# A change to a kernel

A Trainium2 kernel in raw Bass. Each change is traced through the code before it is run; then its result is given, and at the end why.

## The inputs

From the reference program:

~~~python
kernel_name = 'mk_sandwich_d1_jaxref_r4_2db92d'
_drawn_inputs = setup_inputs
def setup_inputs(seed: int=0):
    np.random.seed(seed)
    _w = jnp.asarray
    def _L0_attn_setup():
        import jax, jax.numpy as jnp
        import numpy as np
        DIM = 256
        EPS = 1e-05
        def _layernorm(x, w, b):
            mu = jnp.mean(x, axis=-1, keepdims=True)
            var = jnp.mean(jnp.square(x - mu), axis=-1, keepdims=True)
            return (x - mu) * jax.lax.rsqrt(var + EPS) * w + b
        key = jax.random.key(seed)
        ks = jax.random.split(key, 7)
        C = DIM
        x = jax.random.normal(ks[0], (4, 1024, C), dtype=jnp.float32)
        norm_w = jnp.ones((C,), dtype=jnp.float32)
        norm_b = jnp.zeros((C,), dtype=jnp.float32)
        s = 1.0 / np.sqrt(C)
        qkv_w = jax.random.uniform(ks[1], (3 * C, C), dtype=jnp.float32, minval=-s, maxval=s)
        qkv_b = jax.random.uniform(ks[2], (3 * C,), dtype=jnp.float32, minval=-s, maxval=s)
        proj_w = jax.random.uniform(ks[3], (C, C), dtype=jnp.float32, minval=-s, maxval=s)
        proj_b = jax.random.uniform(ks[4], (C,), dtype=jnp.float32, minval=-s, maxval=s)
        return {'x': x, 'norm_w': norm_w, 'norm_b': norm_b, 'qkv_w': qkv_w, 'qkv_b': qkv_b, 'proj_w': proj_w, 'proj_b': proj_b}
    _L0_attn_in = _L0_attn_setup()
    def _L0_ffn_setup():
        import jax, jax.numpy as jnp
        import numpy as np
        B, M, D = (4, 512, 256)
        N, P = (64, 32)
        key = jax.random.key(seed)
        k1, k2, k3, k4 = jax.random.split(key, 4)
        x = jax.random.normal(k1, (B, M, D), dtype=jnp.float32)
        phi = jax.random.normal(k2, (D, N, P), dtype=jnp.float32) * (1.0 / np.sqrt(D))
        W = jax.random.normal(k3, (N, D, D), dtype=jnp.float32) * (1.0 / np.sqrt(D))
        b = jax.random.normal(k4, (N, D), dtype=jnp.float32) * 0.01
        return {'x': x, 'phi': phi, 'W': W, 'b': b}
    _L0_ffn_in = _L0_ffn_setup()
    _d = {'L0_attn_x': _L0_attn_in['x'], 'L0_attn_norm_w': _L0_attn_in['norm_w'], 'L0_attn_norm_b': _L0_attn_in['norm_b'], 'L0_attn_qkv_w': _L0_attn_in['qkv_w'], 'L0_attn_qkv_b': _L0_attn_in['qkv_b'], 'L0_attn_proj_w': _L0_attn_in['proj_w'], 'L0_attn_proj_b': _L0_attn_in['proj_b'], 'L0_ffn_phi': _L0_ffn_in['phi'], 'L0_ffn_W': _L0_ffn_in['W'], 'L0_ffn_b': _L0_ffn_in['b']}
    _x0 = _d['L0_attn_x']
    _d['L0_attn_x'] = jax.random.normal(jax.random.fold_in(jax.random.key(seed), 1), (2, 2048, 256), dtype=_x0.dtype)
    del _x0
    return _d
def setup_inputs(seed=0):
    import zlib
    import numpy as np
    out = dict(_drawn_inputs(seed))
    spreads = {'L0_attn_norm_w': (1.0, 0.2), 'L0_attn_norm_b': (0.0, 0.1)}
    factors = {'L0_attn_proj_b': 8.0, 'L0_ffn_b': 8.0}
    for name, (base, spread) in spreads.items():
        noise = np.random.default_rng([zlib.crc32(name.encode()), seed]).standard_normal(out[name].shape)
        drawn = base * np.exp(spread * noise) if base else spread * noise
        out[name] = jnp.asarray(drawn.astype(out[name].dtype))
    for name, factor in factors.items():
        out[name] = (out[name] * factor).astype(out[name].dtype)
    return out
~~~

## The kernel

This version passes the check below. Parts that the changes do not touch are left out, as marked.

~~~python
import math
from contextlib import ExitStack
import concourse.bass as bass
from concourse import mybir
F32 = mybir.dt.float32
F16 = mybir.dt.float16
I32 = mybir.dt.int32
# ... lines 8 to 13 stand in the diff
S_SCALE = 2.0 ** 12
E_LOG = 14 * math.log(2.0)
TOP_EXP = 13
class Arena:
    def __init__(self, tensor, words):
        self.tensor, self.words, self.at = tensor, words, 0
    def take(self, words, dtype=F32, rows=P):
        assert self.at + words <= self.words, (self.at, words, self.words)
        view = self.tensor[0:rows, self.at:self.at + words]
        self.at += words
        return view if dtype == F32 else view.bitcast(dtype)
PASSED = []
def wait_apart(eng, sem, value):
    eng.wait_ge(sem, value)
    eng.sem_inc(PASSED[0], 1)
class Count:
    def __init__(self, eng, sem):
        self.eng, self.sem, self.base, self.n = eng, sem, 0, 0
    def add(self, ins):
        ins.then_inc(self.sem, 1)
        self.n += 1
        return ins
    def wait(self):
        self.eng.wait_ge(self.sem, self.base + self.n)
    def wait_apart(self):
        wait_apart(self.eng, self.sem, self.base + self.n)
# ... lines 40 to 46 left out
def build(nc, x, norm_w, norm_b, qkv_w, qkv_b, proj_wT, proj_b, phi, ffn_w, ffn_bT, out):
    B, T, C = x.shape
    N, D, _ = ffn_w.shape
    NP = phi.shape[1] * phi.shape[2]
    Q = phi.shape[2]
    NJ = T // P
    K = C // P
    KS = 3 * K
    NB = NP // 512
    NT = NP // P
    TB = 512 // P
    EP = P // Q
    GJ = 4
    XG = B * NJ // GJ
    NG = NJ // GJ
    assert (B, K, TB) == (2, 2, 4)
    x_v = x.rearrange("b (p j) c -> p b j c", j=NJ)
# ... lines 64 to 69 stand in the diff
            return ctx.enter_context(nc.sbuf_tensor(name, shape, dt))
        def sem(name):
            return ctx.enter_context(nc.semaphore(name))
        xres = sb("xres", [P, B, NJ, C])
        phs = sb("phs", [P, 2, K, NP], F16)
        xT1 = sb("xT1", [P, 2, K, T], F16)
        ident = sb("ident", [P, P])
        ones = sb("ones", [1, P])
        tcount = sb("tcount", [1, 1])
        epst = sb("epst", [P, 4])
        A_sb = sb("A_sb", [P, B, K, C])
        abc = sb("abc", [P, B, C])
        bT = sb("bT", [P, K, N])
# ... lines 83 to 92 left out
        yf = r_y[:, :].rearrange("p (b t c) -> p b t c", b=B, t=NT)
# ... lines 94 to 115 left out
        a = Arena(r_1, 6144)
        phf = a.take(K * NP).rearrange("p (k n) -> p k n", k=K)
        junk = a.take(KS * C).rearrange("p (s c) -> p s c", s=KS)
        a = Arena(r_2, 6656)
        Wt = a.take(4096).rearrange("p (w n k e) -> p w n k e", w=2, n=EP, k=K)
        xT = a.take(1024).rearrange("p (w c) -> p w c", w=2)
        xd = a.take(GJ * C).rearrange("p (j c) -> p j c", j=GJ)
        xbuf = sb("xbuf", [P, 4, C + 1])
        a = Arena(r_1, 6144)
        sF = a.take(2048).rearrange("p (w s n) -> p w s n", w=2, s=B)
        shl = a.take(2048, F16).rearrange("p (w h s n) -> p w h s n", w=2, h=2, s=B)
        dS = a.take(1024).rearrange("p (w n) -> p w n", w=2)
# ... lines 128 to 134 stand in the diff
        a = Arena(r_2, 6656)
        eT = a.take(2048, F16).rearrange("p (w h m) -> p w h m", w=4, h=2)
        c1 = a.take(512).rearrange("p (w c) -> p w c", w=2)
        u = a.take(512).rearrange("p (w c) -> p w c", w=2)
        fo = a.take(512).rearrange("p (w c) -> p w c", w=2)
        fz = a.take(512).rearrange("p (w c) -> p w c", w=2)
        sm = Arena(small, 480)
        bcol, qbc = sm.take(KS), sm.take(KS)
        mvx = sm.take(64).rearrange("p (b j s) -> p b j s", b=B, j=NJ)
        rx = sm.take(96).rearrange("p (s b j) -> p s b j", s=3, b=B)
        mvy = sm.take(16).rearrange("p (i s) -> p i s", s=2)
# ... lines 146 to 155 left out
        ymx = sm.take(NT)
# ... lines 157 to 163 left out
        bk = [ctx.enter_context(nc.psum_tensor(f"bk{i}", [P, 512], F32)) for i in range(4)]
        par_loaded, rows_loaded = sem("par_loaded"), sem("rows_loaded")
# ... lines 166 to 168 left out
        pool_const = sem("pool_const")
# ... lines 170 to 179 left out
        A_done, A_evac = sem("A_done"), sem("A_evac")
        abc_done, abc_ready = sem("abc_done"), sem("abc_ready")
        gmax_in, gmax_out = sem("gmax_in"), sem("gmax_out")
        phi_split = sem("phi_split")
        hT_done, hT_evac = sem("hT_done"), sem("hT_evac")
        y_done, y_read = sem("y_done"), sem("y_read")
        nx_ready, x1_ready, x1a_ready = sem("nx_ready"), sem("x1_ready"), sem("x1a_ready")
        mvy_ready, ry_ready, mv2_ready = sem("mvy_ready"), sem("ry_ready"), sem("mv2_ready")
        r3_ready, x3_ready, x3h_ready, x3l_ready = sem("r3_ready"), sem("x3_ready"), sem("x3h_ready"), sem("x3l_ready")
        xd_ready, x3T_done, x3Th_ready, x3Tl_ready = sem("xd_ready"), sem("x3T_done"), sem("x3Th_ready"), sem("x3Tl_ready")
        d_done, s_ready, d_copied, s_split, slots_used = (
# ... lines 191 to 197 stand in the diff
        eT_done, eTh_ready, eTl_ready, comb_done = (
            sem("eT_done"), sem("eTh_ready"), sem("eTl_ready"), sem("comb_done"))
        c1_ready, u_ready, fin_ready = sem("c1_ready"), sem("u_ready"), sem("fin_ready")
# ... lines 201 to 207 stand in the diff
        def _(sp):
            def load_x(g):
                b, j = g * GJ // NJ, g * GJ % NJ
                sp.dma_start(xres[:, b, j:j + GJ, :], x_v[:, b, j:j + GJ, :]).then_inc(x_loaded[g], 16)
            load_x(0)
            load_x(1)
            sp.dma_start(w_raw, qkv_w.rearrange("(s p) c -> p s c", p=P)).then_inc(par_loaded, 16)
            sp.dma_start(wbc, norm_w.rearrange("(o c) -> o c", o=1).broadcast_to([P, C])).then_inc(par_loaded, 16)
            sp.dma_start(bbc, norm_b.rearrange("(o c) -> o c", o=1).broadcast_to([P, C])).then_inc(par_loaded, 16)
            sp.dma_start(qbc, qkv_b).then_inc(par_loaded, 16)
            sp.dma_start(wpT, proj_wT.rearrange("(k p) e -> p k e", p=P)).then_inc(par_loaded, 16)
            for g in range(2, XG):
                load_x(g)
# ... lines 221 to 235 stand in the diff
            for i in range(2):
                sp.wait_ge(d_stored[i], 16 * (NB * NJ // 2 + 1))
# ... lines 238 to 245 stand in the diff
                sp.dma_start(out_v[:, b, bass.ds(j, 1), :].rearrange("p j c -> p (j c)"),
                             fo[:, w, :]).then_inc(out_stored[w], 16)
            with sp.Fori(0, NJ - 1) as j:
                sp.wait_ge(m0_ready, j + 1)
                sp.dma_start(dB, d_dram[bass.ds(j + 1, 1)].rearrange("j p n -> p (j n)")).then_inc(dB_loaded, 16)
                store(1, j, 2 * j + 1)
                store(0, j, 2 * j + 2)
            store(1, NJ - 1, 2 * NJ - 1)
            store(0, NJ - 1, 2 * NJ)
            for i in range(2):
                sp.wait_ge(out_stored[i], 16 * (NJ + 1))
        @block.gpsimd
        def _(pool):
            own = Count(pool, pool_own)
            pool.sem_inc(fin_ready, 2)
            own.add(nc.gpsimd.memset(ident[:, :], 0.0))
# ... lines 262 to 265 left out
            own.wait()
            nc.gpsimd.affine_select(out=ident[:, :], in_=ident[:, :], compare_op=ALU.not_equal, fill=1.0,
                                    base=0, pattern=[[-1, P]], channel_multiplier=1).then_inc(pool_const, 1)
            def rsqrt(o, v):
                n = v.shape[1]
                return nc.gpsimd.tensor_tensor(o, v, epst[:, 0:1].broadcast_to([P, n]), ALU.pow)
            for g in range(XG):
# ... lines 273 to 278 left out
                own.wait()
                own.add(nc.gpsimd.tensor_scalar(e2, e1, EPS, 0.0, ALU.mult, ALU.add))
                own.wait()
                own.add(nc.gpsimd.tensor_tensor(e2, e2, v, ALU.add))
                own.wait()
                rsqrt(rx[:, 1, b, j:j + GJ], e2).then_inc(rstd_x, 1)
                if g % 2 == 1:
                    t8 = slice(j - GJ, j + GJ)
                    own.add(rsqrt(rx[:, 0, b, t8], ve[:, 0:8]))
                    own.wait()
                    own.add(nc.gpsimd.tensor_tensor(rx[:, 2, b, t8], mvx[:, b, t8, 0], rx[:, 0, b, t8], ALU.mult))
                    own.wait()
                    nc.gpsimd.tensor_scalar(rx[:, 2, b, t8], rx[:, 2, b, t8], -1.0, 0.0,
                                            ALU.mult, ALU.add).then_inc(nx_ready, 1)
                if g == 1:
                    pool.wait_ge(par_loaded, 16 * N_PAR)
                    nc.gpsimd.tensor_tensor(w_aug[:, :, 0:C], w_raw, wbc.unsqueeze(1).broadcast_to([P, KS, C]),
# ... lines 296 to 298 left out
            nc.gpsimd.partition_all_reduce(gm[:, 0:1], pm[:, 0:1], P, bass.bass_isa.ReduceOp.max).then_inc(gmax_out, 1)
            def bias_row(g):
                pool.wait_ge(x1_ready, g + 1)
                for b in range(B):
                    if g == 0:
                        pool.wait_ge(abc_ready, b + 1)
                    ins = nc.gpsimd.tensor_tensor(x1a[:, g % 2, :, b, :], x1a[:, g % 2, :, b, :],
                                                  abc[:, b:b + 1, :].broadcast_to([P, GJ, C]), ALU.add)
                ins.then_inc(x1a_ready, 1)
            def norm_terms(mv, r, n, scale):
                own.wait()
                own.add(nc.gpsimd.tensor_scalar(ve[:, 0:8], mv[:, :, 1], EPS, scale ** -2, ALU.add, ALU.mult))
                own.wait()
                own.add(rsqrt(r, ve[:, 0:8]))
                own.wait()
                own.add(nc.gpsimd.tensor_tensor(n, mv[:, :, 0], r, ALU.mult))
                own.wait()
# ... lines 316 to 341 left out
            nc.gpsimd.partition_all_reduce(gm[:, 1:2], pm[:, 1:2], P, bass.bass_isa.ReduceOp.max).then_inc(gmax_out, 1)
            pool.wait_ge(gmax_in, 3)
            def finish(b, j, seq, n):
# ... lines 345 to 347 left out
                own.add(nc.gpsimd.tensor_tensor(t[:, 0:1], zz[:, w, bass.ds(j, 1), 0], zz[:, w, bass.ds(j, 1), 1], ALU.add))
                own.wait()
                own.add(nc.gpsimd.tensor_tensor(t[:, 1:2], t[:, 0:1], epst[:, 2:3], ALU.pow))
                own.wait()
                own.add(nc.gpsimd.tensor_tensor(t[:, 2:3], t[:, 1:2], isg[:, 1:2], ALU.mult))
                own.wait()
                own.add(nc.gpsimd.tensor_tensor(t[:, 3:4], t[:, 2:3], mvC[:, w, 1:2], ALU.mult))
                own.wait()
# ... lines 356 to 358 left out
                own.wait()
                own.add(rsqrt(t[:, 4:5], t[:, 3:4]))
                own.wait()
                own.add(nc.gpsimd.tensor_tensor(t[:, 5:6], t[:, 4:5], t[:, 2:3], ALU.mult))
                own.wait()
                own.add(nc.gpsimd.tensor_tensor(t[:, 6:7], t[:, 5:6], mvC[:, w, 0:1], ALU.mult))
                own.wait()
                own.add(nc.gpsimd.tensor_tensor(t[:, 7:8], ny[:, bass.ds(2 * j + b, 1)], t[:, 6:7], ALU.subtract))
                own.wait_apart()
                own.add(nc.gpsimd.tensor_scalar(fz[:, w, :], u[:, w, :], t[:, 5:6], t[:, 7:8], ALU.mult, ALU.add))
                own.wait()
                wait_apart(pool, out_stored[w], 16 * n + 16)
                nc.gpsimd.tensor_tensor(fo[:, w, :], fz[:, w, :],
                                        xres[:, b, bass.ds(j, 1), :].rearrange("p j c -> p (j c)"),
                                        ALU.add).then_inc(fin_ready, 1)
            finish(1, 0, 0, 0)
            with pool.Fori(1, NJ) as j:
                own.enter(j - 1, 22)
                finish(0, j - 1, 2 * j - 1, j - 1)
                finish(1, j, 2 * j, j)
                own.leave(NJ - 1)
            finish(0, NJ - 1, 2 * NJ - 1, NJ - 1)
        @block.scalar
        def _(act):
            act.dma_start(pb_row, proj_b.rearrange("(o c) -> o c", o=1)).then_inc(rows_loaded, 16)
            act.dma_start(bT[:, :, :], ffn_bT.rearrange("(k p) n -> p k n", p=P)).then_inc(rows_loaded, 16)
# ... lines 385 to 390 stand in the diff
            copy(U, bk[2][:, :].rearrange("p (k c) -> p k c", k=K)).then_inc(wprod_evac, 1)
            copy(g_row, bk[3][0:1, 0:C + 1]).then_inc(wprod_evac, 1)
            copy(u_row, psL[0:1, 1536:1536 + C]).then_inc(wprod_evac, 1)
            def x1(g, half):
                if half == 0:
                    act.wait_ge(nx_ready, 3 + g // 2)
                    if g >= 2:
                        act.wait_ge(y_read, GJ * (g - 1))
                for jj in (2 * half, 2 * half + 1):
                    for b in range(B):
                        t = g * GJ + jj
# ... lines 402 to 405 left out
            for b in range(B):
                act.wait_ge(xh_used, NJ * (b + 1))
                copy(S_sb[:, b, 0, :], psL[:, 2 * b * 512:2 * b * 512 + C + 1]).then_inc(S_evac, 1)
                copy(S_sb[:, b, 1, P:], psL[:, (2 * b + 1) * 512:(2 * b + 1) * 512 + P + 1]).then_inc(S_evac, 1)
                act.wait_ge(crow_done, b + 1)
                copy(S_sb[:, b, 1, 0:P], bk[2][:, b * P:(b + 1) * P]).then_inc(crow_evac, 1)
                copy(c_row[:, b * C:(b + 1) * C], bk[3][0:1, b * C:(b + 1) * C]).then_inc(crow_evac, 1)
                act.wait_ge(R_done, b + 1)
                copy(R[:, b], bk[0][:, :].rearrange("p (k c) -> p k c", k=K)).then_inc(R_evac, 1)
                copy(r_row[:, b * C:(b + 1) * C], bk[1][0:1, b * C:(b + 1) * C]).then_inc(R_evac, 1)
                act.wait_ge(arow_done, b + 1)
                arow = psL[0:1, 1024:1024 + C] if b else bk[2][0:1, C:2 * C]
                copy(a_row[:, b * C:(b + 1) * C], arow, scale=1.0 / math.sqrt(C)).then_inc(arow_evac, 1)
                act.wait_ge(A_done, b + 1)
                copy(A_sb[:, b], psL[:, b * 512:(b + 1) * 512].rearrange("p (k c) -> p k c", k=K),
                     scale=1.0 / math.sqrt(C)).then_inc(A_evac, 1)
                act.wait_ge(abc_done, b + 1)
                copy(abc[:, b, :], bk[1][:, b * C:(b + 1) * C]).then_inc(abc_ready, 1)
                if b == 0:
                    x1(0, 0)
                    x1(0, 1)
            def dispatch(nb, j):
                act.wait_ge(d_done, nb * NJ + (j + 1))
                act.wait_ge(s_split, nb * NJ + (j + 1))
                for s in range(B):
                    ins = nc.scalar.activation(sF[:, j % 2, s, :], bk[j % 2][:, :], ACT.Sigmoid, scale=kap[:, s:s + 1])
                ins.then_inc(s_ready, 1)
                act.wait_ge(d_stored[j % 2], nb * (8 * NJ) + (16 * (j // 2) + 16))
                copy(dS[:, j % 2, :], bk[j % 2][:, :]).then_inc(d_copied, 1)
# ... lines 435 to 447 stand in the diff
                    act.wait_ge(y_done, t - 1)
                copy(xT[:, t % 2, :], bk[0 if t < 2 * GJ and t % 2 else 2][:, :]).then_inc(hT_evac, 1)
            def x3_hiT(t):
                act.wait_ge(x3T_done, t + 1)
                pv = bk[2 + t % 2][:, :].rearrange("p (w k t) -> p w k t", w=2, k=K)
                copy(xT1[:, 0, :, t * P:(t + 1) * P], pv[:, 0])
                copy(xdT[:, 0, :, t * P:(t + 1) * P], pv[:, 1]).then_inc(x3Th_ready, 1)
            def x3_float(g, half):
                if half == 0:
                    act.wait_ge(r3_ready, g + 1)
                    if g:
# ... lines 459 to 464 left out
            def x3_hi(g):
                act.wait_ge(x3_ready, 2 * g + 2)
                for b in range(B):
                    ins = copy(x3n[:, b, g * GJ:(g + 1) * GJ, 0, :], x3f[:, :, b, :])
# ... lines 469 to 521 left out
            with act.Fori(1, NB) as nb:
                block_act(nb)
            def y_hi(i):
                b, h = y_lots[i]
                t4 = slice(4 * h, 4 * h + 4)
                nc.scalar.activation(yhl[:, b, t4, 0, :], yf[:, b, t4, :], ACT.Identity,
                                     scale=sg[:, 1:2]).then_inc(yh_ready, 1)
            def hi(m, gq):
                act.wait_ge(eT_done, m + 1)
                act.wait_ge(comb_done, m + 1)
                copy(eT[:, gq, 0, :], bk[gq % 2][:, :]).then_inc(eTh_ready, 1)
            def expo(b, j, half):
                src, dst = (psL, E1) if b else (l0, E0)
                w = 1 - b
                nc.scalar.activation(dst[:, 1024 * half:1024 * half + 1024], src[:, 1024 * half:1024 * half + 1024],
                                     ACT.Exp, bias=ebias[:, w:w + 1], scale=kap[:, 0:1],
                                     accum_out=zz[:, w, bass.ds(j, 1), half]).then_inc(
                                         E1_ready if b else E0_ready, 1)
            def c1_copy(b, seq, m_end):
                act.wait_ge(comb_done, m_end + 4)
                act.wait_ge(u_ready, seq + 1)
                copy(c1[:, 1 - b, :], bk[3 - b][:, 256:512]).then_inc(c1_ready, 1)
# ... lines 544 to 548 left out
                hi(8 * j + 2, 2)
                expo(0, j, 1)
                c1_copy(0, 2 * j - 1, 8 * j)
                hi(8 * j + 3, 3)
            def comb_act(j):
                hi(8 * j - 4, 0)
                hi(8 * j - 3, 1)
                c1_copy(1, 2 * j - 2, 8 * j - 4)
                hi(8 * j - 2, 2)
                act.wait_ge(m1_ready, j + 1)
                expo(1, j, 0)
                hi(8 * j - 1, 3)
# ... lines 561 to 580 stand in the diff
            hi(2, 2)
            y_hi(3)
            hi(3, 3)
            y_hi(4)
            hi(4, 0)
            y_hi(5)
            act.wait_ge(m1_ready, 2)
            expo(1, 1, 0)
            hi(5, 1)
            c1_copy(1, 0, 4)
            y_hi(6)
            hi(6, 2)
# ... lines 593 to 597 left out
                comb_act(j)
            hi(8 * NJ - 4, 0)
            hi(8 * NJ - 3, 1)
            c1_copy(1, 2 * NJ - 2, 8 * NJ - 4)
            hi(8 * NJ - 2, 2)
            hi(8 * NJ - 1, 3)
            c1_copy(0, 2 * NJ - 1, 8 * NJ)
        @block.vector
        def _(dve):
            own = Count(dve, dve_own)
            V = nc.vector
            dve.sem_inc(s_split, 2)
# ... lines 610 to 615 stand in the diff
            own.add(V.memset(xbuf[:, :, C:C + 1], 1.0))
            def stats(g):
                b, j = g * GJ // NJ, g * GJ % NJ
                dve.wait_ge(x_loaded[g], 16)
                if g >= 2:
                    dve.wait_ge(stats_x, g - 1)
                for i in range(GJ):
                    own.add(V.bn_stats(stat[:, g % 2, i, :], xres[:, b, j + i, :]))
                own.wait()
                for i in range(GJ):
                    ins = V.bn_aggr(mvx[:, b, j + i, :], stat[:, g % 2, i, :])
                ins.then_inc(stats_x, 1)
            stats(0)
            for g in range(XG):
                if g + 1 < XG:
                    stats(g + 1)
                if g == 1:
                    dve.wait_ge(par_loaded, 16 * N_PAR)
                    for s in range(KS):
                        own.add(V.tensor_tensor_reduce(junk[:, s, :], w_raw[:, s, :], bbc, 1.0, 0.0, ALU.mult, ALU.add,
                                                       bcol[:, s:s + 1]))
                    own.wait()
                    V.tensor_tensor(w_aug[:, :, C], bcol, qbc, ALU.add).then_inc(wbias_ready, 1)
                b, j = g * GJ // NJ, g * GJ % NJ
                dve.wait_ge(rstd_x, g + 1)
                if g == 0:
                    own.wait()
                for i in range(GJ):
# ... lines 644 to 646 left out
                    V.tensor_scalar(xbuf[:, t % 4, 0:C], xres[:, b, j + i, :], mvx[:, b, j + i, 0:1],
                                    rx[:, 1, b, j + i:j + i + 1], ALU.subtract, ALU.mult).then_inc(xh_ready, 1)
            def pow2_scale(i):
                c = slice(i, i + 1)
                own.add(V.tensor_scalar(gm[:, c], gm[:, c], 2.0 ** -100, None, ALU.max))
                own.wait()
                own.add(V.tensor_scalar(gm[:, c].bitcast(I32), gm[:, c].bitcast(I32), 0x7F800000, None, ALU.bitwise_and))
                own.wait()
                own.add(V.tensor_scalar(isg[:, c], gm[:, c], 2.0 ** -TOP_EXP, None, ALU.mult))
                own.wait()
                own.add(V.reciprocal(sg[:, c], isg[:, c]))
                own.wait()
            def xhat(t):
                if t >= 2:
                    dve.wait_ge(hT_done, t - 1)
                for b in range(B):
                    ins = V.tensor_scalar(xbuf[:, 2 * (t % 2) + b, 0:C], xres[:, b, t, :],
# ... lines 664 to 669 left out
            V.tensor_reduce(pm[:, 0:1], phf.rearrange("p k n -> p (k n)"), AX_X, ALU.max,
                            apply_absolute_value=True).then_inc(gmax_in, 1)
            dve.wait_ge(gmax_out, 1)
            pow2_scale(0)
            own.add(V.tensor_scalar(kap[:, 0:1], isg[:, 0:1], 1.0 / X_SCALE, None, ALU.mult))
            own.add(V.tensor_scalar(kap[:, 1:2], isg[:, 0:1], -1.0 / X_SCALE, None, ALU.mult))
            own.add(V.tensor_scalar(phs[:, 0], phf, sg[:, 0:1], None, ALU.mult))
            own.wait()
            V.scalar_tensor_tensor(phs[:, 1].rearrange("p k n -> p (k n)"), phf.rearrange("p k n -> p (k n)"),
                                   sg[:, 0:1], phs[:, 0].rearrange("p k n -> p (k n)"), ALU.mult,
                                   ALU.subtract).then_inc(phi_split, 1)
            def attn(t):
# ... lines 682 to 684 left out
                V.tensor_tensor(yb[:, t % GJ], bk[1 if t < 2 * GJ and t % 2 else 3][:, :].rearrange("p (b c) -> p b c", b=B),
                                x1a[:, t // GJ % 2, t % GJ], ALU.add).then_inc(y_read, 1)
            def x3_loT(t):
# ... lines 688 to 690 left out
                V.tensor_tensor(xT1[:, 1, :, cols], pv[:, 0], xT1[:, 0, :, cols], ALU.subtract)
                V.tensor_tensor(xdT[:, 1, :, cols], pv[:, 1], xdT[:, 0, :, cols], ALU.subtract).then_inc(x3Tl_ready, 1)
            def split(nb, j):
                dve.wait_ge(s_ready, nb * NJ + (j + 1))
                dve.wait_ge(slots_used, nb * NJ + (j + 1))
                own.add(V.tensor_scalar(shl[:, j % 2, 0], sF[:, j % 2], S_SCALE, None, ALU.mult))
                own.wait()
                V.scalar_tensor_tensor(shl[:, j % 2, 1], sF[:, j % 2], S_SCALE, shl[:, j % 2, 0],
                                       ALU.mult, ALU.subtract).then_inc(s_split, 1)
            def residual(g):
                dve.wait_ge(ry_ready, g + 1)
                for i in range(8):
                    t = g * GJ + i // 2
                    own.add(V.scalar_tensor_tensor(xres[:, i % 2, t, :], yb[:, i // 2, i % 2, :], ry[:, i:i + 1],
                                                   xres[:, i % 2, t, :], ALU.mult, ALU.add))
                own.wait()
            def stats_x2(g):
                if g:
                    dve.wait_ge(r3_ready, g)
                for i in range(8):
                    own.add(V.bn_stats(stat[:, 1, i, :], xres[:, i % 2, g * GJ + i // 2, :]))
                own.wait()
                for i in range(8):
                    ins = V.bn_aggr(mv2[:, i, :], stat[:, 1, i, :])
                ins.then_inc(mv2_ready, 1)
            def stats_y(g, half):
                dve.wait_ge(y_read, g * GJ + 2 * half + 2)
                for i in range(4 * half, 4 * half + 4):
                    own.add(V.bn_stats(stat[:, 0, i, :], yb[:, i // 2, i % 2, :]))
                if half == 1:
                    own.wait()
                    for i in range(8):
                        ins = V.bn_aggr(mvy[:, i, :], stat[:, 0, i, :])
# ... lines 724 to 786 left out
                    if j % 4 == 2:
                        y_bias(nb - 1, j // 4)
                if not last:
                    split(nb + 1, 0)
                slots_out(nb)
            def slots_out(nb):
                dve.wait_ge(slots_used, nb * NJ + (NJ + 2))
                for k in range(K):
                    for b in range(B):
                        i = k * B + b
                        V.tensor_scalar(slT[:, k, :, b, :],
# ... lines 798 to 815 stand in the diff
                own.enter(nb - 1, NJ + TB)
                block_dve(nb, False)
                own.leave(NB - 2)
            block_dve(NB - 1, True)
            def lo(m, gq):
                dve.wait_ge(eTh_ready, m + 1)
                V.tensor_tensor(eT[:, gq, 1, :], bk[gq % 2][:, :], eT[:, gq, 0, :], ALU.subtract).then_inc(eTl_ready, 1)
            def maxima(j, w, last):
                own.wait()
                own.add(V.tensor_reduce(m1[:, w:w + 1], m4[:, 4 * w:4 * w + 4], AX_X, ALU.max))
                own.wait()
                V.tensor_scalar(ebias[:, w:w + 1], m1[:, w:w + 1], kap[:, 1:2], E_LOG, ALU.mult, ALU.add).then_inc(last, 1)
            def add_max(j, kb):
                c = slice(512 * kb, 512 * kb + 512)
                own.add(V.tensor_tensor_reduce(l0[:, c], psL[:, c], dB[:, c], 1.0, -3.0e38, ALU.add, ALU.max,
                                               m4[:, 4 + kb:5 + kb]))
            def tail(b, seq):
                w = 1 - b
                dve.wait_ge(c1_ready, seq + 1)
                own.add(V.tensor_tensor(u[:, w, :], bk[3 - b][:, 0:256], c1[:, w, :], ALU.add))
                own.wait()
                own.add(V.bn_stats(stat[:, 0, w, :], u[:, w, :]))
                own.wait_apart()
                V.bn_aggr(mvC[:, w, :], stat[:, 0, w, :]).then_inc(u_ready, 1)
            def l_max(j, kb):
                dve.wait_ge(l_done, 4 * j + kb + 1)
                own.add(V.tensor_reduce(m4[:, kb:kb + 1], psL[:, 512 * kb:512 * kb + 512], AX_X, ALU.max))
# ... lines 843 to 868 left out
            def y_lo(i):
# ... lines 870 to 872 left out
                V.scalar_tensor_tensor(yhl[:, b, t4, 1, :], yf[:, b, t4, :], sg[:, 1:2], yhl[:, b, t4, 0, :],
# ... lines 874 to 876 left out
            y_bias(NB - 1, 0)
            l_max(0, 2)
            y_bias(NB - 1, 1)
            l_max(0, 3)
            maxima(0, 0, m1_ready)
            y_bias(NB - 1, 2)
# ... lines 883 to 890 left out
            y_bias(NB - 1, 3)
            own.wait()
            V.tensor_reduce(pm[:, 1:2], ymx, AX_X, ALU.max).then_inc(gmax_in, 1)
# ... lines 894 to 896 left out
            dve.sem_inc(gmax_in, 1)
# ... lines 898 to 920 left out
                own.leave(NJ - 2)
            lo(8 * NJ - 4, 0)
            lo(8 * NJ - 3, 1)
            dve.wait_ge(fin_ready, 2 * NJ - 1)
            tail(1, 2 * NJ - 2)
            lo(8 * NJ - 2, 2)
            lo(8 * NJ - 1, 3)
            dve.wait_ge(fin_ready, 2 * NJ)
            tail(0, 2 * NJ - 1)
        @block.tensor
        def _(pe):
# ... lines 932 to 937 stand in the diff
                wq, wk, wv = w_aug[:, 0:K], w_aug[:, K:2 * K], w_aug[:, 2 * K:3 * K]
                for i in range(K):
                    for k in range(K):
                        mm(bk[i][:, 0:C + 1], wk[:, k, i * P:(i + 1) * P], wq[:, k, :], start=(k == 0), stop=(k == K - 1))
                for i in range(K):
                    for k in range(K):
                        mm(bk[2][:, i * C:(i + 1) * C], wv[:, k, i * P:(i + 1) * P], wpT[:, k, :], start=(k == 0), stop=(k == K - 1))
                for k in range(K):
                    mm(bk[3][0:1, 0:C + 1], wk[:, k, C:C + 1], wq[:, k, :], start=(k == 0), stop=(k == K - 1))
                for k in range(K):
                    ins = mm(psL[0:1, 1536:1536 + C], wv[:, k, C:C + 1], wpT[:, k, :], start=(k == 0), stop=(k == K - 1))
                ins.then_inc(wprod_done, 1)
            def s_tile(t):
                b, j = t // NJ, t % NJ
                pe.wait_ge(xh_ready, t + 1)
                for k in range(K):
                    o = (b * K + k) * 512
                    ins = mm(psL[:, o:o + C + 1 - k * P], xbuf[:, t % 4, k * P:(k + 1) * P], xbuf[:, t % 4, k * P:],
                             start=(j == 0), stop=(j == NJ - 1))
                ins.then_inc(xh_used, 1)
            def c_row_step(b):
                pe.wait_ge(S_evac, K * (b + 1))
                nc.tensor.transpose(bk[2][:, b * P:(b + 1) * P], S_sb[:, b, 0, P:C], ident[:, :])
                for k in range(K):
                    ins = mm(bk[3][0:1, b * C + k * P:b * C + (k + 1) * P], S_sb[:, b, k, C:C + 1], ident[:, :],
                             start=True, stop=True)
                ins.then_inc(crow_done, 1)
            def R_step(b):
                if b:
                    pe.wait_ge(R_evac, 2)
                for k in range(K):
                    mm(bk[1][0:1, b * C:(b + 1) * C], S_sb[:, b, k, C:C + 1], U[:, k, :], start=(k == 0), stop=False)
                mm(bk[1][0:1, b * C:(b + 1) * C], tcount[:, :], u_row, start=False, stop=True)
                pe.wait_ge(crow_evac, 2 * (b + 1))
                for i in range(K):
                    for k in range(K):
                        mm(bk[0][:, i * C:(i + 1) * C], S_sb[:, b, k, i * P:(i + 1) * P], U[:, k, :], start=(k == 0), stop=False)
                    ins = mm(bk[0][:, i * C:(i + 1) * C], c_row[:, b * C + i * P:b * C + (i + 1) * P], u_row, start=False, stop=True)
                ins.then_inc(R_done, 1)
            def A_step(b):
                pe.wait_ge(R_evac, 2 * (b + 1))
                arow = psL[0:1, 1024:1024 + C] if b else bk[2][0:1, C:2 * C]
                for k in range(K):
                    mm(arow, G[:, k, C:C + 1], R[:, b, k, :], start=(k == 0), stop=False)
                mm(arow, g_row[:, C:C + 1], r_row[:, b * C:(b + 1) * C], start=False, stop=True).then_inc(arow_done, 1)
                for i in range(K):
                    o = b * 512 + i * C
                    for k in range(K):
                        mm(psL[:, o:o + C], G[:, k, i * P:(i + 1) * P], R[:, b, k, :], start=(k == 0), stop=False)
# ... lines 987 to 994 stand in the diff
            for t in range(B * NJ):
                if t == 3 * GJ:
                    weight_products()
                if t == NJ:
                    pe.wait_ge(pool_const, 1)
                    pe.wait_ge(wprod_evac, 5)
                s_tile(t)
                if t == NJ + 2:
                    c_row_step(0)
                if t == NJ + 4:
                    R_step(0)
# ... lines 1006 to 1016 left out
            def h_transpose(t):
# ... lines 1018 to 1025 left out
                for b in range(B):
                    for k in range(K):
                        i = b * K + k
                        ins = nc.tensor.transpose(h_banks(t)[0][:, i * P:(i + 1) * P],
                                                  xbuf[:, 2 * (t % 2) + b, k * P:(k + 1) * P], ident[:, :])
                ins.then_inc(hT_done, 1)
            def h_product(t):
# ... lines 1033 to 1042 left out
                for b in range(B):
                    for k in range(K):
                        i = b * K + k
                        ins = mm(h_banks(t)[1][:, b * C:(b + 1) * C], xT[:, t % 2, i * P:(i + 1) * P],
                                 A_sb[:, b, k, :], start=(k == 0), stop=(k == K - 1))
                ins.then_inc(y_done, 1)
            def x3_transpose(t):
# ... lines 1050 to 1058 left out
                for w in range(2):
                    for k in range(K):
                        src = xd[:, jj, k * P:(k + 1) * P] if w else x3f[:, jj, 1, k * P:(k + 1) * P]
                        o = (w * K + k) * P
                        ins = nc.tensor.transpose(bk[2 + t % 2][:, o:o + P], src, ident[:, :])
                ins.then_inc(x3T_done, 1)
            def d_tile(nb, j):
                pe.wait_ge(d_copied, nb * NJ + (j + 1))
                for k in range(K):
                    for hx, hp in ((0, 0), (0, 1), (1, 0)):
                        ins = mm(bk[j % 2][:, :], xdT[:, hx, k, j * P:(j + 1) * P], phs[:, hp, k, bass.ds(nb * 512, 512)],
                                 start=(k == 0 and hx + hp == 0), stop=(k == K - 1 and hx == 1))
                ins.then_inc(d_done, 1)
            def slots(nb, j):
                pe.wait_ge(s_split, nb * NJ + (j + 3))
                for k in range(K):
                    for b in range(B):
                        i = k * B + b
                        if j == 0:
                            pe.wait_ge(slots_evac, nb * 4 + (i + 1))
                        for hx, hs in ((0, 0), (0, 1), (1, 0)):
                            ins = mm(psL[:, i * 512:(i + 1) * 512], x3n[:, b, j, hx, k * P:(k + 1) * P],
                                     shl[:, j % 2, hs, b, :], start=(j == 0 and hx + hs == 0), stop=(j == NJ - 1 and hx == 1))
                ins.then_inc(slots_used, 1)
            def y_product(yb_, q):
# ... lines 1084 to 1108 stand in the diff
                tx, ty, tz = gx * GJ, gy * GJ, gz * GJ
                if not Z:
                    h_transpose(tx)
                    h_transpose(tx + 1)
                    h_product(tx)
                    h_transpose(tx + 2)
                    h_product(tx + 1)
                    h_transpose(tx + 3)
                    h_product(tx + 2)
                    h_product(tx + 3)
                    if Y:
                        x3_transpose(ty)
# ... lines 1121 to 1164 left out
                        x3_transpose(ty + 1)
                        x3_transpose(ty + 2)
                        x3_transpose(ty + 3)
            def slots_ahead(nb, j, last):
                slots(nb, j)
                if j + 2 < NJ:
                    d_tile(nb, j + 2)
                elif not last:
                    d_tile(nb + 1, j + 2 - NJ)
            def block_pe(nb, last):
                for j in range(NJ):
# ... lines 1176 to 1183 stand in the diff
            def logits(j, kbs):
                for kb in kbs:
                    for k in range(K):
                        for hx, hp in ((0, 0), (0, 1), (1, 0)):
                            ins = mm(psL[:, kb * 512:(kb + 1) * 512], xT1[:, hx, k, bass.ds(j * P, P)],
                                     phs[:, hp, k, kb * 512:(kb + 1) * 512],
                                     start=(k == 0 and hx + hp == 0), stop=(k == K - 1 and hx == 1))
                    ins.then_inc(l_done, 1)
            def turn(b, j, m, gq):
                pe.wait_ge(E1_ready if b else E0_ready, 2 * j + 1 + gq // 2)
                pe.wait_ge(eTl_ready, m + 1)
                E = E1 if b else E0
                for i in range(4):
                    o = gq * 512 + i * P
                    ins = nc.tensor.transpose(bk[gq % 2][:, i * P:(i + 1) * P], E[:, o:o + P], ident[:, :])
                ins.then_inc(eT_done, 1)
            def high(b, seq, m, gq):
# ... lines 1201 to 1203 left out
                for i in range(4):
                    t = gq * 4 + i
                    mm(bk[3 - b][:, :], eT[:, gq, 0, i * P:(i + 1) * P], yhl[:, b, t].rearrange("p h c -> p (h c)"),
                       start=(t == 0), stop=False)
            def low(b, m, gq):
                pe.wait_ge(eTl_ready, m + 3)
                for i in range(4):
                    t = gq * 4 + i
                    ins = mm(bk[3 - b][:, 256:512], eT[:, gq, 1, i * P:(i + 1) * P], yhl[:, b, t, 0, :],
# ... lines 1213 to 1256 left out
                turn(1, j, m + 1, 1)
                low(0, m - 2, 2)
                comb_batch1(j, m, False)
            def logits0(kb):
                pe.wait_ge(slots_evac, NB * 4 + kb + 1)
                logits(0, (kb,))
            logits0(0)
            logits0(1)
            for q in range(TB):
                y_product(NB - 1, q)
                if q < 2:
# ... lines 1268 to 1274 stand in the diff
            comb_batch1(0, 0, True)
            comb_pe(1, True)
            with pe.Fori(2, NJ) as j:
                comb_pe(j, False)
            m = 8 * NJ
            turn(0, NJ - 1, m - 3, 1)
            low(1, m - 5, 3)
            high(0, 2 * NJ - 1, m - 4, 0)
            turn(0, NJ - 1, m - 2, 2)
            high(0, 2 * NJ - 1, m - 3, 1)
            turn(0, NJ - 1, m - 1, 3)
# ... lines 1286 to 1291 left out
def kernel(**inputs):
# ... lines 1293 to 1309 left out
    for name, a in laid.items():
        a = np.ascontiguousarray(a)
        arrays[f"in_{name}"] = a
        args.append(nc.dram_tensor(f"in_{name}", a.shape, mybir.dt.from_np(a.dtype), kind="ExternalInput").ap())
    out = nc.dram_tensor("out", laid["x"].shape, F32, kind="ExternalOutput").ap()
# ... lines 1315 to 1317 left out
~~~

## The check

Each version is built for the chip and then run in the instruction-level simulator with its race detector on. The run must end, and the outputs must be finite and agree with the reference within bounds. A version can fail by a data race, a semaphore race, a deadlock, NaN or inf, wrong values, a read of memory that it has not written, or a refusal by the build. The simulator fills memory that was never written with NaN and refuses most reads of bytes that still belong to an earlier tile.

## Change 1, to the kernel above

~~~diff
--- before.py
+++ after.py
@@ -8,6 +8,7 @@
 ALU = mybir.AluOpType
 ACT = mybir.ActivationFunctionType
 AX_X = mybir.AxisListType.X
+AX_XY = mybir.AxisListType.XY
 P = 128
 EPS = 1e-5
 X_SCALE = 2.0 ** 10
@@ -64,6 +65,8 @@
     out_v = out.rearrange("b (p j) c -> p b j c", j=NJ)
     phi_v = phi.rearrange("(k p) n q -> p k (n q)", p=P)
     w_v = ffn_w.rearrange("(t n) (k p) e -> t p n k e", n=EP, p=P)
+    b_dram = nc.dram_tensor("expert_bias", [N, Q, D], F32, kind="Internal").ap()
+    b_v = b_dram.rearrange("(t n) q e -> t (n q) e", n=EP)
     d_dram = nc.dram_tensor("logit_difference", [NJ, P, NP], F32, kind="Internal").ap()
     with ExitStack() as ctx:
         def sb(name, shape, dt=F32):
@@ -128,7 +131,8 @@
         a = Arena(r_2, 6656)
         a.take(4096)
         slT = a.take(2048).rearrange("p (k n b q) -> p k n b q", k=K, n=TB * EP, b=B)
-        yT = a.take(512).rearrange("p (e b n) -> p e b n", e=K, b=B)
+        by = a.take(512).rearrange("p (w c) -> p w c", w=2)
+        b_rows = by[0:N, 0]
         a = Arena(r_1, 6144)
         E1, E0, l0 = a.take(2048), a.take(2048), a.take(2048)
         dB = r_xdT[:, 0:2048]
@@ -191,7 +195,9 @@
             sem("d_done"), sem("s_ready"), sem("d_copied"), sem("s_split"), sem("slots_used"))
         d_stored = [sem(f"d_stored{i}") for i in range(2)]
         slots_evac = sem("slots_evac")
-        yTp_done, yT_ready, yN_done, yN_evac = sem("yTp_done"), sem("yT_ready"), sem("yN_done"), sem("yN_evac")
+        yp_done, y_out, ymx_ready = sem("yp_done"), sem("y_out"), sem("ymx_ready")
+        brow_done, brow_ready, b_stored = sem("brow_done"), sem("brow_ready"), sem("b_stored")
+        b_loaded = [sem(f"b_loaded{i}") for i in range(2)]
         yh_ready, yl_ready = sem("yh_ready"), sem("yl_ready")
         l_done, m1_ready, m0_ready, E1_ready, E0_ready = (
             sem("l_done"), sem("m1_ready"), sem("m0_ready"), sem("E1_ready"), sem("E0_ready"))
@@ -201,7 +207,6 @@
         dB_loaded = sem("dB_loaded")
         out_stored = [sem(f"out_stored{i}") for i in range(2)]
         y_lots = [(b, h) for b in (1, 0) for h in range(NT // 4)]
-        YT0 = 2
         N_PAR = 5
         block = ctx.enter_context(nc.Block())
         @block.sync
@@ -221,15 +226,21 @@
             sp.dma_start(phf, phi_v).then_inc(phi_loaded, 16)
             for w in range(2):
                 sp.dma_start(Wt[:, w], w_v[w]).then_inc(W_loaded[w], 16)
+            sp.wait_ge(b_stored, 16)
+            for w in range(2):
+                sp.dma_start(by[:, w], b_v[w]).then_inc(b_loaded[w], 16)
             def block_io(nb, with_y):
                 for j in range(NJ):
                     sp.wait_ge(d_copied, nb * NJ + (j + 3))
                     sp.dma_start(d_dram[j, :, bass.ds(nb * 512, 512)], dS[:, j % 2, :]).then_inc(d_stored[j % 2], 16)
                     if with_y and j % 4 == 3:
                         q = j // 4
-                        sp.wait_ge(yTp_done, (nb - 1) * TB + (q + 1))
+                        sp.wait_ge(yp_done, (nb - 1) * TB + (q + 1))
                         sp.dma_start(Wt[:, q % 2], w_v[bass.ds((nb - 1) * TB + (q + 2), 1)].rearrange(
                             "t p n k e -> p (t n) k e")).then_inc(W_loaded[q % 2], 16)
+                        sp.wait_ge(y_out, (nb - 1) * TB + (q + 3))
+                        sp.dma_start(by[:, q % 2], b_v[bass.ds((nb - 1) * TB + (q + 2), 1)].rearrange(
+                            "t p e -> p (t e)")).then_inc(b_loaded[q % 2], 16)
             block_io(0, False)
             with sp.Fori(1, NB) as nb:
                 block_io(nb, True)
@@ -238,8 +249,10 @@
             sp.wait_ge(slots_used, NB * NJ + 2)
             sp.dma_start(dB, d_dram[0]).then_inc(dB_loaded, 16)
             for q in range(2):
-                sp.wait_ge(yTp_done, (NB - 1) * TB + q + 1)
+                sp.wait_ge(yp_done, (NB - 1) * TB + q + 1)
                 sp.dma_start(Wt[:, q % 2], w_v[(NB - 1) * TB + q + 2]).then_inc(W_loaded[q % 2], 16)
+                sp.wait_ge(y_out, (NB - 1) * TB + q + 3)
+                sp.dma_start(by[:, q % 2], b_v[(NB - 1) * TB + q + 2]).then_inc(b_loaded[q % 2], 16)
             def store(b, j, fin):
                 wait_apart(sp, fin_ready, fin + 2)
                 w = 1 - b
@@ -385,6 +398,10 @@
             act.sem_inc(d_copied, 2)
             def copy(o, i, scale=1.0):
                 return nc.scalar.activation(o, i, ACT.Copy, scale=scale)
+            act.wait_ge(brow_done, 1)
+            copy(b_rows, bk[3][0:N, 0:C]).then_inc(brow_ready, 1)
+            act.wait_ge(brow_ready, 1)
+            act.dma_start(b_dram, b_rows.unsqueeze(1).broadcast_to([N, Q, C])).then_inc(b_stored, 16)
             act.wait_ge(wprod_done, 1)
             copy(G[:, 0, :], bk[0][:, 0:C + 1]).then_inc(wprod_evac, 1)
             copy(G[:, 1, :], bk[1][:, 0:C + 1]).then_inc(wprod_evac, 1)
@@ -435,13 +452,6 @@
             def block_act(nb):
                 for j in range(NJ):
                     dispatch(nb, j)
-                    if j % 4 == 0 and j > 0:
-                        y_evac(nb - 1, j // 4 - 1)
-                y_evac(nb - 1, 3)
-            def y_evac(yb_, q):
-                act.wait_ge(yN_done, yb_ * TB + (q + 2))
-                copy(yf[:, :, bass.ds(yb_ * TB + q, 1), :].rearrange("p b t c -> p b (t c)"),
-                     bk[3][:, :].rearrange("p (b c) -> p b c", b=B)).then_inc(yN_evac, 1)
             def xT_evac(t):
                 act.wait_ge(hT_done, t + 1)
                 if t >= 2:
@@ -561,20 +571,15 @@
                 expo(1, j, 1)
                 batch1_act(j)
             act.wait_ge(slots_used, NB * NJ + 2)
-            y_evac(NB - 1, 0)
-            y_evac(NB - 1, 1)
             act.wait_ge(m1_ready, 1)
             expo(1, 0, 0)
             expo(1, 0, 1)
-            y_evac(NB - 1, 2)
             hi(0, 0)
             act.wait_ge(m0_ready, 1)
             expo(0, 0, 0)
-            y_evac(NB - 1, 3)
             expo(0, 0, 1)
             hi(1, 1)
             act.wait_ge(gmax_in, 3)
-            act.wait_ge(yN_evac, NB * TB + 1)
             y_hi(0)
             y_hi(1)
             y_hi(2)
@@ -610,6 +615,7 @@
             dve.sem_inc(slots_evac, 4)
             dve.sem_inc(eTl_ready, 2)
             dve.sem_inc(u_ready, 2)
+            dve.sem_inc(y_out, 2)
             for i in range(2):
                 dve.sem_inc(d_stored[i], 16)
                 dve.sem_inc(out_stored[i], 16)
@@ -798,18 +804,14 @@
                                         psL[:, i * 512:(i + 1) * 512].rearrange("p (n q) -> p n q", q=Q),
                                         1.0 / (X_SCALE * S_SCALE), None, ALU.mult).then_inc(slots_evac, 1)
             def y_bias(yb_, q):
-                dve.wait_ge(yTp_done, yb_ * TB + (q + 1))
-                dve.wait_ge(yN_done, yb_ * TB + (q + 1))
-                own.wait()
-                for e in range(K):
-                    V.tensor_tensor(
-                        yT[:, e].rearrange("p b (n q) -> p b n q", q=Q),
-                        bk[2][:, e * 256:(e + 1) * 256].rearrange("p (n b q) -> p b n q", n=EP, b=B),
-                        bT[:, e, bass.ds((yb_ * TB + q) * EP, EP)].unsqueeze(1).unsqueeze(3).broadcast_to([P, B, EP, Q]),
-                        ALU.add).then_inc(yT_ready, 1)
-                dve.wait_ge(yT_ready, (yb_ * TB + q) * 2 + 4)
-                own.add(V.tensor_reduce(ymx[:, bass.ds(yb_ * TB + q, 1)], yT.rearrange("p e b n -> p (e b n)"),
-                                        AX_X, ALU.max, apply_absolute_value=True))
+                i = yb_ * TB + q
+                dve.wait_ge(yp_done, i + 1)
+                wait_apart(dve, b_loaded[q % 2], yb_ * (8 * TB) + (16 * (q // 2) + 16))
+                yt = yf[:, :, bass.ds(i, 1), :].rearrange("p b t c -> p b (t c)")
+                V.tensor_tensor(yt, bk[2 + q % 2][:, :].rearrange("p (b c) -> p b c", b=B),
+                                by[:, q % 2].unsqueeze(1).broadcast_to([P, B, C]), ALU.add).then_inc(y_out, 1)
+                wait_apart(dve, y_out, i + 3)
+                own.add(V.tensor_reduce(ymx[:, bass.ds(i, 1)], yt, AX_XY, ALU.max, apply_absolute_value=True))
             split(1, 0)
             slots_out(0)
             with dve.Fori(1, NB - 1) as nb:
@@ -932,6 +934,11 @@
             mm = nc.tensor.matmul
             pe.sem_inc(slots_used, 2)
             pe.sem_inc(comb_done, 4)
+            pe.wait_ge(rows_loaded, 32)
+            pe.wait_ge(pool_const, 1)
+            for k in range(K):
+                ins = mm(bk[3][0:N, k * P:(k + 1) * P], bT[:, k, :], ident[:, :], start=True, stop=True)
+            ins.then_inc(brow_done, 1)
             def weight_products():
                 pe.wait_ge(waug_ready, 1)
                 pe.wait_ge(wbias_ready, 1)
@@ -987,8 +994,6 @@
                     ins = mm(psL[:, o:o + C], g_row[:, i * P:(i + 1) * P], r_row[:, b * C:(b + 1) * C], start=False, stop=True)
                 ins.then_inc(A_done, 1)
             def abc_step(b):
-                if b == 0:
-                    pe.wait_ge(rows_loaded, 32)
                 pe.wait_ge(arow_evac, b + 1)
                 mm(bk[1][:, b * C:(b + 1) * C], ones[:, :], a_row[:, b * C:(b + 1) * C], start=True, stop=False)
                 mm(bk[1][:, b * C:(b + 1) * C], ones[:, :], pb_row, start=False, stop=True).then_inc(abc_done, 1)
@@ -1084,25 +1089,13 @@
                 pe.wait_ge(W_loaded[q % 2], yb_ * (8 * TB) + (16 * (q // 2) + 16))
                 if q == 0:
                     pe.wait_ge(slots_evac, yb_ * 4 + 8)
-                pe.wait_ge(yT_ready, (yb_ * TB + q) * 2 + YT0)
-                for n in range(EP):
-                    for e in range(K):
-                        for k in range(K):
-                            o = e * 256 + n * 64
-                            ins = mm(bk[2][:, o:o + 64], Wt[:, q % 2, n, k, e * P:(e + 1) * P],
-                                     slT[:, k, q * EP + n].rearrange("p b q -> p (b q)"), start=(k == 0), stop=(k == K - 1))
-                ins.then_inc(yTp_done, 1)
-            def y_turn(yb_, q):
-                pe.wait_ge(yT_ready, (yb_ * TB + q) * 2 + YT0 + 2)
-                pe.wait_ge(yN_evac, yb_ * TB + q + 1)
+                pe.wait_ge(y_out, yb_ * TB + (q + 1))
                 for b in range(B):
-                    for e in range(K):
-                        o = b * 256 + e * P
-                        ins = nc.tensor.transpose(bk[3][:, o:o + P], yT[:, e, b, :], ident[:, :])
-                ins.then_inc(yN_done, 1)
-            pe.sem_inc(yT_ready, YT0)
-            pe.sem_inc(yN_evac, 1)
-            pe.sem_inc(yN_done, 1)
+                    for k in range(K):
+                        for n in range(EP):
+                            ins = mm(bk[2 + q % 2][n * Q:(n + 1) * Q, b * C:(b + 1) * C], slT[:, k, q * EP + n, b, :],
+                                     Wt[:, q % 2, n, k, :], start=(k == 0), stop=(k == K - 1))
+                ins.then_inc(yp_done, 1)
             for p in range(NG + 2):
                 gx, gy, gz = p, p - 1, p - 2
                 X, Y, Z = gx < NG, 0 <= gy < NG, gz >= 0
@@ -1176,8 +1169,6 @@
                     slots_ahead(nb, j, last)
                     if j % 4 == 1:
                         y_product(nb - 1, j // 4)
-                    if j % 4 == 2:
-                        y_turn(nb - 1, j // 4)
             with pe.Fori(1, NB - 1) as nb:
                 block_pe(nb, False)
             block_pe(NB - 1, True)
@@ -1268,7 +1259,6 @@
                     logits0(q + 2)
                 else:
                     turn(1, 0, q - 2, q - 2)
-                y_turn(NB - 1, q)
             pe.wait_ge(E1_ready, 2)
             pe.wait_ge(m0_ready, 1)
             logits(1, range(4))
~~~

### Trace

1. Hunks in order.
- Adds `AX_XY`.
- Adds DRAM `b_dram` [64, 32, 256] and its view `b_v` [16, 128, 256].
- In `r_2`, words 6144 to 6656 change from `yT` to `by` [P, 2, 256], with `b_rows = by[0:64, 0]`.
- Semaphores: `yTp_done, yT_ready, yN_done, yN_evac` go; `yp_done, y_out, ymx_ready, brow_done, brow_ready, b_stored, b_loaded[2]` come. `YT0` goes.
- SP waits `b_stored`, loads `by`, and refills `by` in `block_io` and in the tail.
- ACT copies `bk[3][0:64, 0:256]` to `b_rows` and stores it 32-fold. `y_evac` and its calls go.
- DVE presets `y_out` to 2. `y_bias` now reads `bk[2 + q % 2]` and `by` and writes `yf` and `ymx`.
- PE makes two products into `bk[3][0:64]` at its start. The `rows_loaded` wait leaves `abc_step`.
- PE `y_product` writes four 32-partition outputs per bank. `y_turn` and its presets go.

2. Bias product. `mm(bk[3][0:N, k * P:(k + 1) * P], bT[:, k, :], ident[:, :], ...)`: stationary [128, 64], moving [128, 128], output [64, 128], which is the transpose of `bT[:, k]`. `rows_loaded` reaches 32 from ACT's two DMAs and `pool_const` reaches 1 from `affine_select`, so both operands are written. Both products use `start=True` in one bank. The PSUM page of the Trainium skill says that this clears bits and not data, and nothing accumulates afterwards, so columns 0:128 survive. The operands are legal.

3. Row store. ACT waits `brow_done` 1, copies, waits `brow_ready` 1, then issues the DMA with source [64, 32 at step 0, 256] into contiguous `b_dram`. A repeated source is allowed. SP waits `b_stored` 16 before it overwrites `by[:, 0]` and reads `b_v[w]`. Row n*32+q of tile t is expert 4t+n. This closes for both DRAM and `by`.

4. Who uses `bk[3]` after the bias product? PE's next writer is `weight_products`, called at t = 3 * GJ = 12: `mm(bk[3][0:1, 0:C + 1], wk[:, k, C:C + 1], wq[:, k, :], ...)`. ACT's `copy(b_rows, bk[3][0:N, 0:C])` reads partition 0, columns 0:256 of the same bank. The overlap is partition 0, columns 0 to 255. Is the write ordered after the read?
The end of the copy is marked by `brow_ready`, and the only printed wait on it is ACT's own `act.wait_ge(brow_ready, 1)`. `weight_products` opens with `pe.wait_ge(waug_ready, 1)` and `pe.wait_ge(wbias_ready, 1)`, and its products follow at once.

5. Transitive order for step 4. `wbias_ready` comes from DVE, after `par_loaded` and its own reductions. The pool's work on `w_aug` follows `par_loaded`, `stats_x` style data and its own count. `xh_ready`, taken for tiles 0 to 11, comes from DVE after `rstd_x` and `x_loaded`. `par_loaded` and `x_loaded` come from SP DMAs issued before `sp.wait_ge(b_stored, 16)`, so they carry no knowledge of ACT's copy. After its row store, ACT's next printed action is `act.wait_ge(wprod_done, 1)`, which waits on PE and gives nothing back to it.
Lines 296 to 298, which hold the end of the `w_aug` instruction, and 644 to 646 are left out; the printed lines around them show no wait on ACT's copy. `b_stored` reaches SP only, and `b_loaded` reaches DVE only in `y_bias`, long after. The read and the later PE write are thus unordered. Time separates them in practice, since twelve tiles of x come between, but no semaphore does. It is also a bank × quadrant conflict by the PSUM page if the two meet.

6. Is there a second gap around `bk[3]`? ACT's `g_row` copy reads it after `wprod_done`, in order with its own earlier copy. DVE first touches `bk[3]` much later, in `attn`. Only the pair in step 4 is open.

7. Does `by` collide inside `r_2`? `Wt`, `xT` and `xd` end at 4096 + 1024 + 1024 = 6144. `slT` spans 4096 to 6144. The late `eT, c1, u, fo, fz` end at 4096. The printed views leave 6144 to 6656 free. Lines 94 to 115 may hold other views and are not visible.

8. `y_product`. Lhs `slT[:, k, q * EP + n, b, :]` is [128, 32], rhs `Wt[:, q % 2, n, k, :]` is [128, 256], and the output is partitions 32n to 32n+32, a legal column tile. For each b, k=0 with `start` visits four quadrants, then k=1 accumulates. The zero region is bank × quadrant, so no neighbour's open group is cleared; b=1 starts only after b=0's group in that quadrant is complete. Values hold.

9. `y_out` counts with preset 2. Product i waits i+1: i=0 needs 1, i=2 needs 3 (add 0 done, bank 2 free), i=15 needs 16 (add 13 done, bank 3 free). The DVE reduce waits i+3, its own add. SP's refill for i+2 waits `y_out` (i)+3, the last reader of that `by` half.

10. `b_loaded` counts: i=0 waits 16, i=2 waits 32, i=4 (yb=1, q=0) waits 32+16=48, i=14 waits 96+32=128. Each half gets one initial load, six from the three looped blocks and one in the tail: 8 × 16 = 128. The counts match.

11. Deadlock? In a block, PE makes product q at j=4q+1, DVE adds at 4q+2, and SP waits at 4q+3 after issuing its store. ACT at j+1 needs only the store of j-1, and at j+2 the store just issued. No cycle appears. At the start ACT waits on PE, which waits on ACT's DMAs and the pool, both already issued.

12. `yf` and `ymx`. ACT's `y_hi` lost its `yN_evac` wait but keeps `gmax_in` 3. DVE raises that only after `own.wait()` over all reductions, each behind its add. Closed. `AX_XY` over [P, 2, 256] gives one value per partition, as `ymx` needs.

13. Weighing. The y path, bias routing and counts hold. The one fault is the start: PE's rewrite of `bk[3]` partition 0 has no wait on `brow_ready`, while ACT's copy of the same words may be outstanding. A detector that follows semaphore order meets it at tile 12, before any later stage. The values would likely be right by timing, so the forecast is a reported data race, with some doubt from the lines left out.

Verdict before the run: it fails with a data race (chance of passing: 17 in 100).

### Result

The version failed with a data race.

~~~text
PsumBankConflict: PSUM bank conflict (core 0): PE WRITE(bk3) and the earlier Activation READ(bk3) both use PSUM bank 7, partitions 0-31, and nothing orders them: the earlier instruction is Activation instruction #3 and engine PE is only synchronized with Activation instructions through #0.
Prior Instruction I-823 : ACT Activation wait:S[brow_done]>=1 out=[dt.float32@r_2_set+6144:[[6656, 64], [1, 256]]] in=[dt.float32@bk3_set:[[512, 64], [1, 256]], 0, 1, 0] func=ActivationFunctionType.Copy  update:S[brow_ready]++1
Current Instruction I-2788 :  PE Matmult out=[dt.float32@bk3_set:[[512, 1], [1, 257]]] in=[dt.float32@r_xn_set+1536:[[8192, 128], [1, 257]], dt.float32@r_xn_set+2306:[[8192, 128], [1, 1]]] start_tensor_calc=True stop_tensor_calc=False tile_size=(128, 32) tile_position=(0, 0) 
~~~

## Trying a fix

Steps 4 and 5 found this. I-823 is the `b_rows` copy, Activation instruction #3, reading `bk3`; I-2788 is the first `weight_products` write there, on partition 0 within partitions 0-31. PE's knowledge through #0 excludes the copy, whose `brow_ready` signal PE never awaits.

~~~diff
--- before.py
+++ after.py
@@ -941,4 +941,5 @@
             ins.then_inc(brow_done, 1)
             def weight_products():
+                pe.wait_ge(brow_ready, 1)
                 pe.wait_ge(waug_ready, 1)
                 pe.wait_ge(wbias_ready, 1)
~~~

The copy raises `brow_ready` at its completion, so PE's wait orders every later write of `bk[3]` after that read. The copy depends only on `brow_done`, raised by PE long before tile 12, so no cycle arises. The count is one increment and never resets. The remaining risk is a hidden fault in the new y path: the reuse of `bk[2]` and `bk[3]` by `high` must be ordered, and older views may share `by` or `yf`. Chance of passing: 82 in 100.

The patched version passed the check.

The run confirms that no fault the check sees remains on this input, the start included; the patched version was not run on a chip. The patch cures the fault: the increment sits on the copy, so completion of the read comes before PE's rewrite. It adds one wait and gives up only the freedom of `weight_products` to run beside the copy. No part of the change is lost, and the printed lines show no other place to mend.

## Why change 1 failed

The deciding rule is the one that the message applies: accesses of two engines to one PSUM bank and partition group need an order, and elapsed work is not one. Before the change no printed ACT read of `bk[3]` precedes `weight_products`, so its waits on `waug_ready` and `wbias_ready` were enough.

A chip has the same gap. The PSUM page of the Trainium skill says that a TensorE write and a ScalarE read of one bank × quadrant at the same time raise `PSUM_COLLISION` and can corrupt the read; a late copy would also read overwritten data in row 0. Twelve tiles of work likely separate the two in time, but nothing enforces it (not run).

The trace in hindsight. The forecast before the run was right. Steps 4 and 5 decided it and hold: one asked who writes `bk[3]` next, the other followed the waits back and found none that carries ACT's copy. Step 5 rested partly on left-out lines of the pool and DVE code; the message's "only synchronized with Activation instructions through #0" settles that doubt. Step 7's doubt about unprinted views in `r_2`, and the counts in steps 9 to 11, found no contradiction in the simulator: the patched version passed with only the one wait added.

To carry over. When a change adds an early use of a PSUM bank that a later phase also uses, find the next access by another engine to the same bank and partition group. Check that a wait, or a chain of waits, orders it after the new use has completed, even when much work lies between.
